# A change to a kernel

A Trainium2 kernel in raw Bass. Each change is traced through the code before it is run; then its result is given, and at the end why.

## The inputs

From the reference program:

~~~python
kernel_name = 'mk_seq_preln_d4_jaxref_r8_83fd7d'
~~~

The reference program's inputs, by name, type and shape:

~~~text
L0_attn_x: float32 [1, 2048, 128]
L0_attn_qkv_w: float32 [128, 384]
L0_attn_qkv_b: float32 [384]
L0_attn_rq_w: float32 [128, 32]
L0_attn_rq_b: float32 [32]
L0_attn_rkv_w: float32 [128, 64]
L0_attn_rkv_b: float32 [64]
L0_attn_rout_w: float32 [32, 128]
L0_attn_rout_b: float32 [128]
L0_attn_out_w: float32 [128, 128]
L0_attn_out_b: float32 [128]
L0_attn_gl_w: float32 [8, 1]
L0_attn_gr_w: float32 [8, 1]
L0_ffn_w_gate: float32 [352, 128]
L0_ffn_w_up: float32 [352, 128]
L0_ffn_w_down: float32 [128, 352]
L1_attn_Wq: float32 [128, 128]
L1_attn_Wk: float32 [128, 128]
L1_attn_Wv: float32 [128, 128]
L1_ffn_rw1: float32 [128, 128]
L1_ffn_rb1: float32 [128]
L1_ffn_rw2: float32 [128, 8]
L1_ffn_rb2: float32 [8]
L1_ffn_we1: float32 [8, 128, 512]
L1_ffn_be1: float32 [8, 512]
L1_ffn_we2: float32 [8, 512, 128]
L1_ffn_be2: float32 [8, 128]
L2_attn_Wq: float32 [128, 128]
L2_attn_Wk: float32 [128, 128]
L2_attn_Wv: float32 [128, 128]
L2_attn_Wo: float32 [128, 128]
L2_attn_q_scale: float32 [16]
L2_attn_k_scale: float32 [16]
L2_ffn_wqkv: float32 [2, 128, 1536]
L2_ffn_q_scale: float32 [2, 64]
L2_ffn_k_scale: float32 [2, 64]
L2_ffn_wo: float32 [2, 512, 128]
L2_ffn_ln_g: float32 [2, 128]
L2_ffn_ln_b: float32 [2, 128]
L2_ffn_w1: float32 [2, 128, 682]
L2_ffn_b1: float32 [2, 682]
L2_ffn_w2: float32 [2, 341, 128]
L2_ffn_b2: float32 [2, 128]
L3_attn_in_proj_w: float32 [772, 128]
L3_attn_conv_w: float32 [512, 4]
L3_attn_conv_b: float32 [512]
L3_attn_dt_bias: float32 [4]
L3_attn_A_log: float32 [4]
L3_attn_D: float32 [4]
L3_attn_norm_w: float32 [256]
L3_attn_out_proj_w: float32 [128, 256]
L3_attn_dec_w: float32 [3, 128]
L3_attn_dec_b: float32 [3]
L3_ffn_router_weight: float32 [128, 16]
L3_ffn_gate_up_proj: float32 [16, 128, 128]
L3_ffn_gate_up_proj_bias: float32 [16, 128]
L3_ffn_down_proj: float32 [16, 64, 128]
L3_ffn_down_proj_bias: float32 [16, 128]
~~~

## The kernel

This version passes the check below. Parts that the changes do not touch are left out, as marked.

~~~python
from contextlib import ExitStack
import numpy as np
import concourse.bass as bass
# ... lines 4 to 9 stand in the diff
P = 128
S = 2048
NT = S // P
CH = 512
NC = S // CH
H = 16
HD = P // H
# ... lines 17 to 24 left out
class Stage:
    def __init__(self, nc, name):
        self.nc, self.name, self.ctx, self.sems = nc, name, ExitStack(), []
    def sb(self, name, shape, dt=F32):
        return self.ctx.enter_context(self.nc.sbuf_tensor(f"{self.name}_{name}", shape, dt))
    def ps(self, name, cols=CH, dt=F32):
        return self.ctx.enter_context(self.nc.psum_tensor(f"{self.name}_{name}", [P, cols], dt))
    def sem(self, name):
        s = self.nc.alloc_semaphore(name=f"{self.name}_{name}")
        self.sems.append(s)
# ... lines 35 to 46 stand in the diff
        self.weights, self.biases, self.head_scales = weights, biases, head_scales
        self.w, self.bqk, self.bvr, self.hs = g.front_w, g.front_bqk, g.front_bvr, g.front_hs
        self.loaded = self.sem("loaded")
        self.count = 16 * (3 + (3 if biases else 0) + (2 if head_scales else 0))
    def load(self, sp):
        for i, a in enumerate(self.weights):
# ... lines 53 to 59 left out
class FirstHead(Stage):
    def __init__(self, nc, name, halves=False):
# ... lines 62 to 68 left out
        self.parts = [[self.sb(f"part{n}{i}", [P, S], BF16) for i in range(3)] for n in ("q", "k")]
        self.pick = self.sb("pick", [HD, 2, 3, P], BF16)
        self.ones_set, self.picks_made, self.picked, self.filled, self.stored = [
            self.sem(n) for n in ("ones_set", "picks_made", "picked", "filled", "stored")]
# ... lines 73 to 109 left out
    def fill(self, act, psF):
# ... lines 111 to 116 left out
class Head:
    def __init__(self, k, i=None, stride=0):
        self.k, self.i, self.stride = k, i, stride
# ... lines 120 to 123 left out
    def count(self, per_head, more=0):
        fixed = self.k * per_head + more
        return fixed if self.i is None else self.i * (self.stride * per_head) + fixed
    def turn(self, per_head, more=0):
        fixed = self.k // 4 * per_head + more
        return fixed if self.i is None else self.i * per_head + fixed
def wait(eng, sem, value):
    if isinstance(value, int) and value <= 0:
        return
    eng.wait_ge(sem, value)
def build_constants(nc, g, x):
    st = Stage(nc, "const")
    made, loaded = st.sem("made"), st.sem("loaded")
    count = [0]
    with st.block() as block:
        @block.sync
        def _(sp):
            sp.dma_start(g.X[:], x[0].rearrange("(t p) d -> p t d", p=P)).then_inc(loaded, 16)
            sp.wait_ge(loaded, 16)
        @block.gpsimd
        def _(pool):
            def chain(ins):
                ins.then_inc(made, 1)
                count[0] += 1
                pool.wait_ge(made, count[0])
            def fill(t, v):
                chain(nc.gpsimd.memset(t, v))
            def keep(t, op, base, cm, step, value, n=P):
                chain(nc.gpsimd.affine_select(out=t, in_=t, compare_op=op, fill=value, base=base,
                                              pattern=[[step, n]], channel_multiplier=cm))
# ... lines 154 to 184 left out
    st = Stage(nc, "storex")
# ... lines 186 to 188 left out
        def _(sp):
            sp.dma_start(out[0].rearrange("(t p) d -> p t d", p=P), g.X[:]).then_inc(stored, 16)
            sp.wait_ge(stored, 16)
    st.close()
def layernorm_transpose(nc, g, name, keep_rows=None, normalise=True, src=None, shifted=False, on_sync=None, on_pool=None):
    st = Stage(nc, name)
    X = g.X if src is None else src
# ... lines 196 to 200 left out
    psT = [st.ps(f"psT{i}") for i in range(2)]
# ... lines 202 to 215 left out
            def _(sp):
                on_sync(sp)
        if on_pool is not None:
            @block.gpsimd
            def _(pool):
                on_pool(pool)
# ... lines 222 to 234 left out
        def _(dve):
            if normalise:
                rows(dve)
            if shifted:
                shift_upper(dve)
# ... lines 240 to 261 left out
    def __init__(self, nc, g, name, shifted=False):
# ... lines 263 to 266 left out
        self.stats_ready, self.moments_ready, self.std_ready, self.rstd_ready, self.xn_ready, self.turned, self.copied, self.upper_copied = [
            self.sem(n) for n in ("stats_ready", "moments_ready", "std_ready", "rstd_ready", "xn_ready", "turned", "copied",
                                  "upper_copied")]
# ... lines 270 to 276 left out
    def root(self, act, first, end):
        act.wait_ge(self.moments_ready, 4 * end)
        self.nc.scalar.activation(self.std[:, 4 * first:4 * end], self.mv[:, 4 * first:4 * end, 1], ACT.Sqrt,
                                  bias=1e-5).then_inc(self.std_ready, 1)
# ... lines 281 to 298 left out
    def copy_out(self, act, psT, c):
        top = P // 2 if self.shifted else P
        act.wait_ge(self.turned, 4 * (c + 1))
        self.nc.scalar.activation(self.g.XnT[0:top, c * CH:(c + 1) * CH], psT[c % 2][0:top, :], ACT.Copy).then_inc(self.copied, 1)
# ... lines 303 to 310 left out
def store_head(eng, g, h, oh, stored, chunks=range(NC)):
# ... lines 312 to 325 left out
    st = Stage(nc, name)
# ... lines 327 to 344 left out
        st.sem(n) for n in ("b_scored", "b_exped", "zeroed", "pv_done", "o_copied")]
# ... lines 346 to 403 left out
            def chain(ins):
                ins.then_inc(split_step, 1)
                steps[0] += 1
                pool.wait_ge(split_step, steps[0])
# ... lines 408 to 563 left out
    st = Stage(nc, name)
# ... lines 565 to 655 left out
            def chain(ins):
                ins.then_inc(split_step, 1)
                steps[0] += 1
                pool.wait_ge(split_step, steps[0])
# ... lines 660 to 792 left out
    pairs, single = [], {}
    for place in range(NT):
        full, rest = divmod(query_block("causal", place), 8)
# ... lines 796 to 801 left out
    for place, kb, n0, n1 in pairs:
# ... lines 803 to 833 left out
    st = Stage(nc, name)
# ... lines 835 to 852 left out
        st.sem(n) for n in ("ones_copied", "v_zeroed", "v_ones_set", "mb_zeroed", "low_set")]
# ... lines 854 to 859 left out
        st.sem(n) for n in ("b_scored", "b_exped", "zeroed", "pv_done", "o_copied")]
# ... lines 861 to 886 left out
        for at, kb, c, low, groups in pieces:
# ... lines 888 to 946 left out
            def chain(ins):
                ins.then_inc(split_step, 1)
                steps[0] += 1
                pool.wait_ge(split_step, steps[0])
# ... lines 951 to 1123 left out
def attention_front(nc, g, name, first, weights, func=None, spread_queries=False):
    st = Stage(nc, name)
# ... lines 1126 to 1129 left out
    parts, stored = first.parts, first.stored
# ... lines 1131 to 1142 left out
        gather = st.sb("gather", [P, P // H, P])
        psN = [st.ps(f"psN{i}") for i in range(2)]
        gathered = st.sem("gather_built")
    def chunk(n):
        return (n % NC, n // NC) if head_scales else (n // 2, n % 2)
    def split(dve, both=range(2)):
# ... lines 1149 to 1289 left out
    st = Stage(nc, name)
    den = g.den
    psD = [st.ps(f"psD{i}") for i in range(4)]
# ... lines 1293 to 1313 left out
    def __init__(self, nc, name, wT, bias_row=None):
        super().__init__(nc, name)
        self.w, self.b = self.sb("w", [P, P]), self.sb("b", [P, P])
        self.wT, self.bias_row, self.loaded = wT, bias_row, self.sem("loaded")
        self.count = 32 if bias_row is not None else 16
# ... lines 1319 to 1322 left out
def project_add(nc, g, name, srcT, weights=None, spread_queries=False, norm=None, add_rows=False, on_sync=None, on_pool=None,
                keep_weights=False):
    st = Stage(nc, name)
    psO = [st.ps(f"psO{i}") for i in range(4)]
    psT = [st.ps(f"psT{i}") for i in range(2 if norm else 0)]
    projected, added, bias_added, rows_added = st.sem("projected"), st.sem("added"), st.sem("bias_added"), st.sem("rows_added")
# ... lines 1329 to 1331 left out
            def _(sp):
                on_sync(sp)
        if on_pool is not None:
            @block.gpsimd
            def _(pool):
                on_pool(pool)
# ... lines 1338 to 1388 left out
NLAT = 64
LH = 4
LD = LH * HD
LCH = S // NLAT
class LatentWeights(Stage):
    def __init__(self, nc, a):
        super().__init__(nc, "latent_w")
        self.rq_w, self.rkv_w, self.rout_w = self.sb("rq_w", [P, LD]), self.sb("rkv_w", [P, 2 * LD]), self.sb("rout_w", [LD, P])
        self.rq_b, self.rk_b, self.rv_b, self.rout_b = [self.sb(*x) for x in (
            ("rq_b", [LD, 1]), ("rk_b", [LD, 1]), ("rv_b", [P, LD]), ("rout_b", [P, 1]))]
        self.gcol, self.a, self.loaded = self.sb("gcol", [P, 2]), a, self.sem("loaded")
# ... lines 1400 to 1409 left out
def latent_mix(nc, g, lw):
    st = Stage(nc, "latent")
    rq_w, rkv_w, rout_w, rq_b, rk_b, rv_b, rout_b, gcol, loaded = (
        lw.rq_w, lw.rkv_w, lw.rout_w, lw.rq_b, lw.rk_b, lw.rv_b, lw.rout_b, lw.gcol, lw.loaded)
# ... lines 1414 to 1423 left out
    mx, den = st.sb("mx", [P, NT * LH]), st.sb("den", [P, NT * LH])
# ... lines 1425 to 1427 left out
    gate = st.sb("gate", [P, S])
# ... lines 1429 to 1440 left out
    with st.block() as block:
# ... lines 1442 to 1505 left out
        def _(act):
# ... lines 1507 to 1509 left out
            for c in range(NC):
                act.wait_ge(rq_projected, c + 1)
                nc.scalar.activation(rqT[:, c * CH:(c + 1) * CH], psB[c][0:LD, :], ACT.Identity,
                                     bias=rq_b[:]).then_inc(rq_ready, 1)
# ... lines 1514 to 1529 left out
        def _(pe):
# ... lines 1531 to 1547 left out
            for n in range(2 * NC):
# ... lines 1549 to 1551 left out
                for i in range(4):
                    src = sc[:, 4 * c + i, 2 * half:2 * half + 2, :].rearrange("p h l -> p (h l)")
                    nc.tensor.transpose(psA[n % 4][:, i * P:(i + 1) * P], src, g.ident[:]).then_inc(transposed, 1)
# ... lines 1555 to 1575 left out
def l0_attn(nc, g, a):
# ... lines 1577 to 1585 left out
    layernorm_transpose(nc, g, "l0a_ln", on_sync=front_w.load)
    attention_front(nc, g, "l0a_front", first, front_w)
    front_w.close()
    window_attention_core(nc, g, "l0a_core", float(1.0 / np.sqrt(HD)), first, bulk_loads)
# ... lines 1590 to 1593 left out
def l1_attn(nc, g, a):
    g.l1_experts = ExpertWeights(nc, a)
    first = FirstHead(nc, "l1a_first", halves=True)
    attention_front(nc, g, "l1a_front", first, g.l1_front)
    g.l1_front.close()
# ... lines 1599 to 1604 stand in the diff
    g.l1_norm.close()
def l2_attn(nc, g, a):
    g.l2_out = OutWeights(nc, "l2a_out_w", a["L2_attn_WoT"])
    first = FirstHead(nc, "l2a_first", halves=True)
    attention_front(nc, g, "l2a_front", first, g.l2_front, func=ACT.Silu, spread_queries=True)
    g.l2_front.close()
    causal_attention_core(nc, g, "l2a_core", 1.0, first, g.l2_out.load)
    attention_normalise(nc, g, "l2a_norm")
    g.l2f = Stage(nc, "l2f")
    g.l2f_weights = LocalWeights(nc, g, g.l2f, a)
    norm = RowNorm(nc, g, "l2f_ln", shifted=True)
    project_add(nc, g, "l2a_out", g.CT, g.l2_out, spread_queries=True, norm=norm, on_sync=g.l2f_weights.load_qkv,
                on_pool=g.l2f_weights.build_masks, keep_weights=True)
    norm.close()
class SplitScores(Stage):
    def __init__(self, nc, name, E, rows):
        super().__init__(nc, name)
        self.E, self.rows, self.pairs, self.K = E, rows, E // 2, 80
        self.WT, self.sel = self.sb("WT", [self.K, S], BF16), self.sb("sel", [96, E // 2, P], BF16)
        self.built = self.sem("built")
    def build(self, nc, pool):
        E, n = self.E, [0]
        v = self.sel[0:E].rearrange("e r m -> e (r m)")
        def chain(ins):
            ins.then_inc(self.built, 1)
            n[0] += 1
            pool.wait_ge(self.built, n[0])
        chain(nc.gpsimd.memset(self.sel[:], 0.0))
        chain(nc.gpsimd.memset(v, 1.0))
        chain(nc.gpsimd.affine_select(out=v, in_=v, compare_op=ALU.is_ge, fill=0.0, base=0,
                                      pattern=[[1, self.pairs * P]], channel_multiplier=-self.rows))
        chain(nc.gpsimd.affine_select(out=v, in_=v, compare_op=ALU.is_ge, fill=0.0, base=self.rows - 1,
                                      pattern=[[-1, self.pairs * P]], channel_multiplier=self.rows))
        for i in (1, 2):
            chain(nc.gpsimd.tensor_copy(self.sel[32 * i:32 * i + E], self.sel[0:E]))
class RouterWeights(Stage):
    def __init__(self, nc, name, E, rw, rb=None, hidden=None):
        super().__init__(nc, name)
        self.rw, self.rb = self.sb("rw", [P, E]), self.sb("rb", [P, E])
        self.w1, self.b1 = self.sb("w1", [P, P]), self.sb("b1", [P, 1])
        self.loaded, self.hidden, self.has_bias = self.sem("loaded"), hidden is not None, rb is not None
        self.loads = [(self.rw[:], rw)]
        if rb is not None:
            self.loads.append((self.rb[:], rb))
        if hidden:
            self.loads += [(self.w1[:], hidden[0]), (self.b1[:], hidden[1])]
# ... lines 1651 to 1657 stand in the diff
        zeroed, p_transposed = st.sem("zeroed"), st.sem("p_transposed")
    rw_s, rb_s, w1, b1, loaded, hidden = weights.rw, weights.rb, weights.w1, weights.b1, weights.loaded, weights.hidden
# ... lines 1660 to 1666 stand in the diff
        st.sem("cleared"), st.sem("hid_done"), st.sem("hid_ready"), st.sem("scored"),
        st.sem("step"), st.sem("exped"), st.sem("transposed"), st.sem("copied"))
    NL = 16 * len(weights.loads)
    with st.block() as block:
        @block.gpsimd
        def _(pool):
            if parts:
                nc.gpsimd.memset(Wp[:], 0.0).then_inc(zeroed, 1)
# ... lines 1675 to 1680 stand in the diff
            if hidden:
                for c in range(NC):
                    nc.tensor.matmul(psH[c][:], w1[:], g.XnT[:, c * CH:(c + 1) * CH], start=True, stop=True).then_inc(hid_done, 1)
            src = hT if hidden else g.XnT
            for t in range(NT):
                if hidden:
                    pe.wait_ge(hid_ready, t // 4 + 1)
                nc.tensor.matmul(psL[:, t * E:(t + 1) * E], src[:, t * P:(t + 1) * P], rw_s[:], start=True, stop=True,
                                 skip_group_check=True).then_inc(scored, 1)
            pe.wait_ge(step, 9)
            if hidden:
                pe.wait_ge(hid_ready, NC)
            for t in range(NT):
                nc.tensor.transpose(psH[t // 4][0:E, t % 4 * P:(t % 4 + 1) * P], g.W[:, t, 0:E], g.ident[:]).then_inc(transposed, 1)
            if parts:
                pe.wait_ge(step, 13)
# ... lines 1697 to 1701 left out
        def _(act):
            if hidden:
                act.wait_ge(loaded, NL)
                for c in range(NC):
                    act.wait_ge(hid_done, c + 1)
                    nc.scalar.activation(hT[:, c * CH:(c + 1) * CH], psH[c][:], ACT.Silu, bias=b1[:]).then_inc(hid_ready, 1)
            act.wait_ge(step, 3)
            nc.scalar.activation(above[:], above[:], ACT.Exp).then_inc(exped, 1)
            for c in range(NC):
                act.wait_ge(transposed, 4 * (c + 1))
                nc.scalar.activation(g.WT[0:E, c * CH:(c + 1) * CH], psH[c][0:E, :], ACT.Copy).then_inc(copied, 1)
# ... lines 1713 to 1717 left out
        def _(dve):
            n = [0]
            def chain(ins):
                ins.then_inc(step, 1)
                n[0] += 1
                dve.wait_ge(step, n[0])
# ... lines 1724 to 1754 left out
class ExpertWeights(Stage):
    E, HID = 8, 512
    J = HID // P
    def __init__(self, nc, a):
        super().__init__(nc, "l1e_w")
        E, HID, J = self.E, self.HID, self.J
        self.w1, self.w2 = self.sb("w1", [P, E, HID]), self.sb("w2", [P, E, J, P])
        self.b1, self.b2 = self.sb("b1", [P, E, J]), self.sb("b2", [E, P])
        self.a, self.loaded = a, self.sem("loaded")
    def load(self, eng):
        a = self.a
        for d, s in ((self.w1[:], a["L1_ffn_we1"].rearrange("e d h -> d e h")),
                     (self.w2[:], a["L1_ffn_we2"].rearrange("e (j p) d -> p e j d", p=P)),
# ... lines 1768 to 1865 stand in the diff
    PR = E // 2
    def __init__(self, nc, a):
        super().__init__(nc, "l3e_w")
        E, I, PR = self.E, self.I, self.PR
        self.gu, self.gub = self.sb("gu", [P, E, 2 * I]), self.sb("gub", [P, PR, 2])
        self.dn, self.dnb = self.sb("dn", [P, PR, P]), self.sb("dnb", [E, P])
        self.a, self.loaded, self.count = a, self.sem("loaded"), 16 * (3 + PR)
    def load(self, sp):
# ... lines 1874 to 1881 left out
def l3_experts(nc, g, ew, parts):
    E, I, PR = ew.E, ew.I, ew.PR
    ALPHA, LIMIT = 1.702, 7.0
    st = Stage(nc, "l3e")
    gu, gub, dn, dnb, loaded = ew.gu, ew.gub, ew.dn, ew.dnb, ew.loaded
    gate = [st.sb(f"gate{i}", [P, CH]) for i in range(3)]
# ... lines 1888 to 1893 left out
    psO = [st.ps(f"psO{i}") for i in range(2)]
# ... lines 1895 to 1898 left out
    with st.block() as block:
        @block.gpsimd
        def _(pool):
            for n in range(len(units)):
# ... lines 1903 to 1905 left out
                nc.gpsimd.tensor_tensor(sg[b][:], sg[b][:], gate[b][:], ALU.mult).then_inc(glu_ready, 1)
# ... lines 1907 to 1909 left out
        def _(pe):
            mm = nc.tensor.matmul
            def inputs(n):
                c, r = units[n]
                xs = g.XnT[:, c * CH:(c + 1) * CH]
# ... lines 1915 to 1919 left out
                mm(psU[n % 2][:], w[:, 1::2], xs, start=True, stop=True).then_inc(in_done, 1)
# ... lines 1921 to 1942 left out
        def _(act):
            def copy_out(c):
                act.wait_ge(down_done, PR * (c + 1))
                nc.scalar.activation(g.CT[:, c * CH:(c + 1) * CH], psO[c % 2][:], ACT.Copy).then_inc(o_ready, 1)
# ... lines 1947 to 1982 left out
    parts = SplitScores(nc, "l3s", 16, GatedExpertWeights.I)
# ... lines 1984 to 1989 left out
FF = 352
# ... lines 1991 to 1998 left out
        self.above = [st.sb(f"{name}above{j}", [P, blocks * QB], BF16) for j in range(7)]
# ... lines 2000 to 2006 left out
    def above_on_act(self, act, j, turn=0):
# ... lines 2008 to 2013 left out
    def block_maxima(self, dve, turn=0):
        dve.wait_ge(self.mag_ready, turn + 1)
        self.nc.vector.tensor_reduce(self.scale[:], self.mag[:], AX.X, ALU.max).then_inc(self.scale_step, 1)
    def scales(self, dve, turn=0):
# ... lines 2018 to 2022 left out
    def divide(self, dve, turn=0):
# ... lines 2024 to 2030 left out
    def add_up(self, pe, out, lo, n, turn=0):
# ... lines 2032 to 2041 left out
    def __init__(self, nc, g, st):
        self.nc, self.g = nc, g
        half, two = st.sb("half", [P, P], BF16), st.sb("two", [P, P], BF16)
        self.step = {0.5: half, 1.0: g.identb, 2.0: two}
        self.minus = st.sb("minus", [P, 7])
    def build(self, dve, built):
        for n, (w, t) in enumerate((x for x in self.step.items() if x[0] != 1.0)):
            self.nc.vector.tensor_scalar(t[:], self.g.identb[:], w, None, ALU.mult).then_inc(built, 1)
        for j in Fp4.ON_ACT:
            self.nc.vector.memset(self.minus[:, j:j + 1], -Fp4.MIDS[j]).then_inc(built, 1)
# ... lines 2052 to 2058 left out
    st = Stage(nc, "l0w")
# ... lines 2060 to 2063 left out
    psT = [st.ps(f"psT{i}") for i in range(5)]
    psQ = [st.ps(f"psQ{i}") for i in range(3)]
    zeroed, loaded, built, summed, signed, multiplied, transposed, copied = [st.sem(n) for n in (
        "zeroed", "loaded", "built", "summed", "signed", "multiplied", "transposed", "copied")]
# ... lines 2068 to 2074 left out
        def _(pool):
            nc.gpsimd.memset(wr[:], 0.0).then_inc(zeroed, 1)
# ... lines 2077 to 2164 left out
    st = Stage(nc, "l0h")
    g.l1_front = FrontWeights(nc, g, "l1a_w", (a["L1_attn_WqT"], a["L1_attn_WkT"], a["L1_attn_WvT"]))
    norm = RowNorm(nc, g, "l1a_ln")
    hid = [st.sb(f"hid{i}", [P, 4, FF]) for i in range(NC)]
# ... lines 2169 to 2174 left out
    psH = st.ps("psH")
    psO = st.ps("psO")
    in_done, silu_ready, hid_ready, summed, signed, multiplied, transposed, copied, out_done, out_added = [st.sem(n) for n in (
        "in_done", "silu_ready", "hid_ready", "summed", "signed", "multiplied", "transposed", "copied", "out_done", "out_added")]
# ... lines 2179 to 2181 left out
        def _(sp):
            g.l1_front.load(sp)
# ... lines 2184 to 2371 left out
def l3_attn(nc, g, a):
    DI, DS, NH, HP, TAPS = 256, 128, 4, 64, 4
# ... lines 2374 to 2379 left out
    loaded = big.sem("loaded")
# ... lines 2381 to 2393 left out
    st = Stage(nc, "l3p")
# ... lines 2395 to 2399 left out
    psD = st.ps("psD")
    u_zeroed, ch_done, u_ready, z_done, z_ready, conv_step, conv_ready, dt_done, sp_step, sp_act, sums_done, built = [
        st.sem(n) for n in ("u_zeroed", "ch_done", "u_ready", "z_done", "z_ready", "conv_step", "conv_ready",
                            "dt_done", "sp_step", "sp_act", "sums_done", "built")]
    with st.block() as block:
        @block.sync
        def _(sp):
            g.l3_experts.load(sp)
# ... lines 2408 to 2465 left out
            def chain(ins):
                ins.then_inc(sp_step, 1)
                n[0] += 1
                dve.wait_ge(sp_step, n[0])
# ... lines 2470 to 2508 left out
    st = Stage(nc, "l3c")
    R = [st.sb(f"R{i}", [P, NH, P]) for i in range(2)]
    E = [st.sb(f"E{i}", [P, NH, P]) for i in range(2)]
# ... lines 2512 to 2523 left out
    psX = [st.ps(f"psX{i}") for i in range(2)]
    psG = [st.ps(f"psG{i}") for i in range(2)]
    psY = [st.ps(f"psY{i}") for i in range(2)]
    loaded, r_ready, pre_done, seg_done, cbm_ready, rows_ready, e_ready, m_ready, x_ready, y_done, s_done, s_step, y_step = [
        st.sem(n) for n in ("loaded", "r_ready", "pre_done", "seg_done", "cbm_ready", "rows_ready", "e_ready", "m_ready",
                            "x_ready", "y_done", "s_done", "s_step", "y_step")]
# ... lines 2530 to 2660 left out
        st2.sem(n) for n in ("scaled", "squared", "rms_step", "t_done", "t_ready", "o_done", "o_added")]
# ... lines 2662 to 2708 left out
BH, BD = 8, 64
BI = BH * BD
# ... lines 2711 to 2719 left out
    base = ((half + np.float32(0.4 * BD)) / np.float32(1.4 * BD)).astype(np.float32)
# ... lines 2721 to 2727 left out
    st = Stage(nc, name)
# ... lines 2729 to 2747 left out
        def _(sp):
            sp.dma_start(gain[:, 0:1], gain_dram).then_inc(loaded, 16)
            sp.dma_start(gain[:, 1:2], bias_dram).then_inc(loaded, 16)
        @block.gpsimd
        def _(pool):
            nc.gpsimd.memset(avg[:], 1.0 / P).then_inc(avg_built, 1)
# ... lines 2754 to 2812 left out
            def root(c):
                act.wait_ge(var_done, c + 1)
                nc.scalar.activation(std[:, 4 * c:4 * c + 4], psV[c % 2][:, 0:4], ACT.Sqrt, bias=1e-5).then_inc(std_ready, 1)
# ... lines 2816 to 2847 left out
            def normalise(c):
                dve.wait_ge(spread, c + 1)
                if c >= 2:
                    dve.wait_ge(out_ready, c - 1)
                nc.vector.tensor_tensor(y[c % 2][:], cen[:, cols(c)], psR[c % 2][:], ALU.mult).then_inc(y_ready, 1)
# ... lines 2853 to 2886 left out
        def _(sp):
            k.load_ffn(sp)
            for t in range(NTAB, NT):
                sp.wait_ge(same_ready, t - NTAB + 1)
                sp.wait_ge(swap_ready, 2 * (t - NTAB + 1))
                k.load_tab(sp, t)
# ... lines 2893 to 2996 left out
def local_attention(nc, g, name, l, k, qT, kT, V, rn, R):
    st = Stage(nc, name)
    NJ = BH // 2
# ... lines 3000 to 3018 left out
        def _(sp):
            k.load_next_qkv(sp)
# ... lines 3021 to 3225 left out
class LocalWeights:
    def __init__(self, nc, g, st, a):
        self.nc, self.g, self.a, self.layer = nc, g, a, 0
        NJ = BH // 2
# ... lines 3230 to 3269 left out
        def chain(ins):
            ins.then_inc(self.masks_built, 1)
            n[0] += 1
            pool.wait_ge(self.masks_built, n[0])
# ... lines 3274 to 3302 left out
        def _(dve):
            nc.vector.tensor_tensor(g.X[:], g.X[:], R[:], ALU.add).then_inc(added, 1)
# ... lines 3305 to 3308 left out
def build(nc, a, out, stages):
# ... lines 3310 to 3312 left out
    def sb(name, shape, dt=F32):
        return ctx.enter_context(nc.sbuf_tensor(name, shape, dt))
# ... lines 3315 to 3353 left out
~~~

## The check

Each version is built for the chip and then run in the instruction-level simulator with its race detector on. The run must end, and the outputs must be finite and agree with the reference within bounds. A version can fail by a data race, a semaphore race, a deadlock, NaN or inf, wrong values, a read of memory that it has not written, or a refusal by the build. The simulator fills memory that was never written with NaN and refuses most reads of bytes that still belong to an earlier tile. The race detector takes semaphore waits and drains, with what follows from them, as order. Queue order serves between TensorE's matmuls and transposes, except in the row-tile case below; on another engine it does not order a compute instruction's write after an earlier compute instruction's read, whatever the distance. It also counts as data races, when nothing orders them, two engines on one PSUM bank and 32-partition quadrant, reads included; two matmuls from different row tiles of one tiling mode into one bank and quadrant; and two Pool instructions in which different Q7 cores both read or both write the same 16 partitions, the cores being counted from each operand's start partition. A wait on an engine's compute instruction covers its earlier compute instructions. Most reads of SBUF or PSUM bytes last written under another tensor's name are refused, padding included.

## Change 1, to the kernel above

~~~diff
--- before.py
+++ after.py
@@ -4,6 +4,7 @@
 from concourse import mybir
 F32 = mybir.dt.float32
 BF16 = mybir.dt.bfloat16
+I32 = mybir.dt.int32
 ALU = mybir.AluOpType
 ACT = mybir.ActivationFunctionType
 AX = mybir.AxisListType
@@ -35,12 +36,13 @@
         return s
     def block(self):
         return self.nc.Block()
-    def close(self, outer=None):
-        self.nc.clear_and_free_semaphores(self.sems + (outer.sems if outer else []))
+    def close(self, *outer):
+        outer = [o for o in outer if o]
+        self.nc.clear_and_free_semaphores(self.sems + [s for o in outer for s in o.sems])
         self.nc.all_engine_barrier()
         self.ctx.close()
-        if outer:
-            outer.ctx.close()
+        for o in outer:
+            o.ctx.close()
 class FrontWeights(Stage):
     def __init__(self, nc, g, name, weights, biases=None, head_scales=None):
         super().__init__(nc, name)
@@ -1599,6 +1601,7 @@
     wide_attention_core(nc, g, "l1a_core", float(1.0 / np.sqrt(np.float32(P))), first, g.l1_experts.load)
     attention_normalise(nc, g, "l1a_norm")
     g.l1_norm = RowNorm(nc, g, "l1f_ln")
+    g.l1_sparse = Dispatch(nc, g)
     g.l1_router = RouterWeights(nc, "l1r_w", 8, a["L1_ffn_rw2"], rb=bcast_row(a["L1_ffn_rb2"], 8),
                                 hidden=(a["L1_ffn_rw1"], col(a["L1_ffn_rb1"])))
     project_add(nc, g, "l1a_out", g.CT, norm=g.l1_norm, add_rows=True, on_sync=g.l1_router.load)
@@ -1651,7 +1654,7 @@
     def load(self, sp):
         for dst, src in self.loads:
             sp.dma_start(dst, src).then_inc(self.loaded, 16)
-def router(nc, g, name, E, weights, parts=None):
+def router(nc, g, name, E, weights, parts=None, sparse=None):
     st = Stage(nc, name)
     if parts:
         Wp, rest, psP = st.sb("Wp", [P, NT, 3, 32], BF16), st.sb("rest", [P, NT, E]), st.ps("psP")
@@ -1660,7 +1663,8 @@
     hT = st.sb("hT", [P, S])
     L = st.sb("L", [P, NT, E])
     gt, above = st.sb("gt", [P, NT, E, E]), st.sb("above", [P, NT, E])
-    rank, mx, den = st.sb("rank", [P, NT, E]), st.sb("mx", [P, NT]), st.sb("den", [P, NT])
+    rank = sparse.rank if sparse else st.sb("rank", [P, NT, E])
+    mx, den = st.sb("mx", [P, NT]), st.sb("den", [P, NT])
     psH = [st.ps(f"psH{i}") for i in range(4)]
     psL = st.ps("psL")
     cleared, hid_done, hid_ready, scored, step, exped, transposed, copied = (
@@ -1675,6 +1679,12 @@
             nc.gpsimd.memset(gt[:], 0.0).then_inc(cleared, 1)
             if parts:
                 parts.build(nc, pool)
+            if sparse:
+                sparse.build(pool)
+        if sparse:
+            @block.sync
+            def _(sp):
+                sparse.store_rows(sp)
         @block.tensor
         def _(pe):
             pe.wait_ge(loaded, NL)
@@ -1768,98 +1778,313 @@
                      (self.b1[:], a["L1_ffn_be1"].rearrange("e (j p) -> p e j", p=P)),
                      (self.b2[:], a["L1_ffn_be2"])):
             eng.dma_start(d, s, allow_slow_non_contiguous=True).then_inc(self.loaded, 16)
-def l1_experts(nc, g, ew, norm, on_sync):
-    E, HID, J = ew.E, ew.HID, ew.J
+class Dispatch(Stage):
+    TILES = 39
+    E, K = 8, 2
+    def __init__(self, nc, g):
+        super().__init__(nc, "l1d")
+        E, NS = self.E, self.K * NT
+        self.nc, self.g = nc, g
+        self.rank = self.sb("rank", [P, NT, E])
+        self.column, self.tile = self.sb("column", [P, P]), self.sb("tile", [P, self.TILES])
+        self.full, self.before = self.sb("full", [P, NT]), self.sb("before", [P, E, E])
+        self.token, self.pad = self.sb("token", [P, NS]), self.sb("pad", [P, 2])
+        self.above, self.ones = self.sb("above", [P, P], BF16), self.sb("ones", [P, P], BF16)
+        self.count = self.sb("count", [P, P + self.TILES + NT + NS + 1], I32)
+        self.x_rows = nc.dram_tensor("l1d_x_rows", [S, P], F32, kind="Internal").ap()
+        self.y_rows = nc.dram_tensor("l1d_y_rows", [self.K * S + P, P], F32, kind="Internal").ap()
+        self.built, self.rows_stored = self.sem("built"), self.sem("rows_stored")
+        self.steps = 0
+    def build(self, pool):
+        nc, E, T, c = self.nc, self.E, self.TILES, self.count
+        def chain(ins):
+            ins.then_inc(self.built, 1)
+            self.steps += 1
+            pool.wait_ge(self.built, self.steps)
+        chain(nc.gpsimd.iota(c[:, 0:P], pattern=[[1, P]], base=0, channel_multiplier=0))
+        chain(nc.gpsimd.iota(c[:, P:P + T], pattern=[[1, T]], base=0, channel_multiplier=0))
+        chain(nc.gpsimd.iota(c[:, P + T:P + T + NT], pattern=[[P, NT]], base=0, channel_multiplier=0))
+        chain(nc.gpsimd.iota(c[:, P + T + NT:P + T + NT + 2 * NT], pattern=[[P, 2 * NT]], base=0, channel_multiplier=1))
+        chain(nc.gpsimd.iota(c[:, P + T + 3 * NT:P + T + 3 * NT + 1], pattern=[[1, 1]], base=self.K * S, channel_multiplier=1))
+        chain(nc.gpsimd.tensor_copy(self.column[:], c[:, 0:P]))
+        chain(nc.gpsimd.tensor_copy(self.tile[:], c[:, P:P + T]))
+        chain(nc.gpsimd.tensor_copy(self.full[:], c[:, P + T:P + T + NT]))
+        chain(nc.gpsimd.tensor_copy(self.token[:], c[:, P + T + NT:P + T + 3 * NT]))
+        chain(nc.gpsimd.tensor_copy(self.pad[:, 0:1], c[:, P + T + 3 * NT:P + T + 3 * NT + 1]))
+        chain(nc.gpsimd.tensor_scalar(self.pad[:, 1:2], self.pad[:, 0:1], -1.0, None, ALU.mult))
+        chain(nc.gpsimd.memset(self.ones[:], 1.0))
+        chain(nc.gpsimd.memset(self.before[:], 1.0))
+        chain(nc.gpsimd.affine_select(out=self.before[:], in_=self.before[:], compare_op=ALU.is_ge, fill=0.0, base=-1,
+                                      pattern=[[1, E], [-1, E]], channel_multiplier=0))
+        chain(nc.gpsimd.affine_select(out=self.above[:], in_=self.ones[:], compare_op=ALU.is_ge, fill=0.0, base=-1,
+                                      pattern=[[1, P]], channel_multiplier=-1))
+    def store_rows(self, sp):
+        sp.dma_start(self.x_rows.rearrange("(t p) d -> p t d", p=P), self.g.norm_rows[:]).then_inc(self.rows_stored, 16)
+def l1_experts(nc, g, ew, norm, on_sync, sparse):
+    E, HID, J, T, K = ew.E, ew.HID, ew.J, sparse.TILES, sparse.K
+    NS, NX, NY, NH = K * NT, 6, 4, 2
     st = Stage(nc, "l1e")
     w1, w2, b1, b2, loaded = ew.w1, ew.w2, ew.b1, ew.b2, ew.loaded
-    h = [st.sb(f"h{i}", [P, J, CH]) for i in range(2)]
-    wc = st.sb("wc", [P, 4, E])
-    psH = [st.ps(f"psH{i}") for i in range(4)]
+    w1_all, w2_all = w1[:].rearrange("p e h -> p (e h)"), w2[:].rearrange("p e j d -> p (e j d)")
+    chosen, among = st.sb("chosen", [P, E, NT], BF16), st.sb("among", [P, K, NT, E])
+    prod = st.sb("prod", [P, T * J * E])
+    gate, number, more = st.sb("gate", [P, NS]), st.sb("number", [P, E]), st.sb("more", [P, E, NT])
+    tiles, ahead, begin = st.sb("tiles", [P, E]), st.sb("ahead", [P, E, E]), st.sb("begin", [P, E])
+    place = st.sb("place", [P, E, NT])
+    slot, low, high = [st.sb(n, [P, NS], I32) for n in ("slot", "low", "high")]
+    slotf, lowf, highf = [st.sb(n, [P, NS]) for n in ("slotf", "lowf", "highf")]
+    where, what = st.sb("where", [P, NS, P]), st.sb("what", [P, NS, 3, T])
+    row, source, target = st.sb("row", [P, T], I32), st.sb("source", [P, T], I32), st.sb("target", [P, T], I32)
+    shift, weight = st.sb("shift", [P, T]), st.sb("weight", [P, T])
+    reached, only, expert = st.sb("reached", [P, T, E]), st.sb("only", [P, T, E]), st.sb("expert", [P, T], I32)
+    order, bias = st.sb("order", [P, T]), st.sb("bias", [P, T, J])
+    xs = [st.sb(f"xs{i}", [P, P]) for i in range(NX)]
+    xT = [st.sb(f"xT{i}", [P, P]) for i in range(3)]
+    w1_now = [st.sb(f"w1_now{i}", [P, HID]) for i in range(2)]
+    h = [st.sb(f"h{i}", [P, J, P]) for i in range(NH)]
+    ys = [st.sb(f"ys{i}", [P, P]) for i in range(NY)]
+    back = st.sb("back", [P, K, NT, P])
+    psD, psR = st.ps("psD"), st.ps("psR")
+    psX = [st.ps(f"psX{i}") for i in range(2)]
+    psH = [st.ps(f"psH{i}") for i in range(2)]
     psO = [st.ps(f"psO{i}") for i in range(2)]
-    psT = [st.ps(f"psT{i}") for i in range(2)]
-    hid_done, hid_ready, out_done, out_added = [st.sem(n) for n in ("hid_done", "hid_ready", "out_done", "out_added")]
-    UH, UO = E * J, E + 1
+    picked, gated, counted, placed, step, high_matched, where_ready, what_ready, tabled, listed, expert_ready, bias_ready = [
+        st.sem(n) for n in ("picked", "gated", "counted", "placed", "step", "high_matched", "where_ready", "what_ready", "tabled", "listed",
+                            "expert_ready", "bias_ready")]
+    gathered = [st.sem(f"gathered{i}") for i in range(NX)]
+    scattered = [st.sem(f"scattered{i}") for i in range(NY)]
+    turned, xT_ready, w1_ready, hid_done, hid_ready, out_done, y_ready, bias_done, added = [
+        st.sem(n) for n in ("turned", "xT_ready", "w1_ready", "hid_done", "hid_ready", "out_done", "y_ready", "bias_done", "added")]
+    fetched = [st.sem(f"fetched{c}") for c in range(NC)]
+    def all_scattered(eng):
+        for i in range(NY):
+            eng.wait_ge(scattered[i], 16 * len(range(i, T, NY)))
+    def fetch(eng, c):
+        y = sparse.y_rows[0:K * S, :].rearrange("(k t p) d -> p k t d", k=K, p=P)
+        for k in range(K):
+            eng.dma_start(back[:, k, 4 * c:4 * c + 4, :], y[:, k, 4 * c:4 * c + 4, :]).then_inc(fetched[c], 16)
     with st.block() as block:
         @block.sync
         def _(sp):
             on_sync(sp)
+            all_scattered(sp)
+            for c in (0, 2):
+                fetch(sp, c)
+        @block.gpsimd
+        def _(pool):
+            pool.wait_ge(sparse.built, sparse.steps)
+            pool.wait_ge(gated, 1)
+            for k in range(K):
+                pool.wait_ge(high_matched, k + 1)
+                part = slice(k * NT, (k + 1) * NT)
+                nc.gpsimd.tensor_tensor(what[:, part, 1, :], what[:, part, 0, :],
+                                        sparse.token[:, part].unsqueeze(2).broadcast_to([P, NT, T]), ALU.mult)
+                nc.gpsimd.tensor_tensor(what[:, part, 2, :], what[:, part, 0, :],
+                                        gate[:, part].unsqueeze(2).broadcast_to([P, NT, T]), ALU.mult).then_inc(what_ready, 1)
+            def gather(n):
+                if n >= NX:
+                    pool.wait_ge(turned, n - NX + 1)
+                nc.gpsimd.indirect_dma_start(xs[n % NX][:], None, sparse.x_rows, bass.IndirectOffsetOnAxis(ap=source[:, n:n + 1], axis=0)
+                                             ).then_inc(gathered[n % NX], 16)
+            def scatter(n):
+                pool.wait_ge(y_ready, n + 1)
+                nc.gpsimd.indirect_dma_start(sparse.y_rows, bass.IndirectOffsetOnAxis(ap=target[:, n:n + 1], axis=0), ys[n % NY][:], None
+                                             ).then_inc(scattered[n % NY], 16)
+            pool.wait_ge(sparse.rows_stored, 16)
+            pool.wait_ge(listed, 1)
+            for n in range(NX):
+                gather(n)
+            pool.wait_ge(listed, 2)
+            for n in range(T):
+                scatter(n)
+                if n + NX < T:
+                    gather(n + NX)
         @block.tensor
         def _(pe):
-            def hid(c, e, xs):
+            mm = nc.tensor.matmul
+            pe.wait_ge(sparse.built, sparse.steps)
+            pe.wait_ge(picked, 1)
+            mm(psD[:, E * NT:2 * E * NT], sparse.ones[:], chosen[:].rearrange("p e t -> p (e t)"), start=True, stop=True,
+               skip_group_check=True).then_inc(counted, 1)
+            mm(psD[:, 0:E * NT], sparse.above[:], chosen[:].rearrange("p e t -> p (e t)"), start=True, stop=False, skip_group_check=True)
+            later = psD[:, 0:E * NT].rearrange("p (e t) -> p e t", e=E)
+            for t in range(NT - 1):
+                ins = mm(later[:, :, t + 1:NT], sparse.ones[:], chosen[:, :, t:t + 1].broadcast_to([P, E, NT - 1 - t]), start=False,
+                         stop=t == NT - 2, skip_group_check=True)
+            ins.then_inc(placed, 1)
+            for n in range(NS):
+                if n % NT == 0:
+                    pe.wait_ge(where_ready, n // NT + 1)
+                    pe.wait_ge(what_ready, n // NT + 1)
+                ins = mm(psR[:, 0:3 * T], where[:, n, :], what[:, n].rearrange("p i t -> p (i t)"), start=n == 0, stop=n == NS - 1)
+            ins.then_inc(tabled, 1)
+            def turn(n):
+                pe.wait_ge(gathered[n % NX], 16 * (n // NX + 1))
+                if n >= 2:
+                    pe.wait_ge(xT_ready, n - 1)
+                nc.tensor.transpose(psX[n % 2][:, 0:P], xs[n % NX][:], g.ident[:]).then_inc(turned, 1)
+            def hid(n):
+                pe.wait_ge(xT_ready, n + 1)
+                if n >= 2:
+                    pe.wait_ge(hid_ready, J * (n - 1))
+                pe.wait_ge(w1_ready, n + 1)
                 for j in range(J):
-                    n = e * J + j
-                    wait(pe, hid_ready, c.count(UH, n - 3))
-                    nc.tensor.matmul(psH[j][:], w1[:, e, j * P:(j + 1) * P], xs, start=True, stop=True).then_inc(hid_done, 1)
-            def outp(c, e):
-                wait(pe, hid_ready, c.count(UH, e * J + J))
-                wait(pe, out_added, c.count(UO, e - 1))
+                    mm(psH[n % 2][:, j * P:(j + 1) * P], w1_now[n % 2][:, j * P:(j + 1) * P], xT[n % 3][:], start=True, stop=True,
+                       skip_group_check=True).then_inc(hid_done, 1)
+            def outp(n):
+                off = nc.tensor.value_load(expert[0:1, n:n + 1], min_val=0, max_val=(E - 1) * HID)
+                pe.wait_ge(hid_ready, J * (n + 1))
+                if n >= 2:
+                    pe.wait_ge(y_ready, n - 1)
+                for j in range(J):
+                    ins = mm(psO[n % 2][:, 0:P], h[n % NH][:, j, :], w2_all[:, bass.ds(off + j * P, P)], start=j == 0, stop=j == J - 1)
+                ins.then_inc(out_done, 1)
+            pe.wait_ge(loaded, 64)
+            pe.wait_ge(expert_ready, 1)
+            turn(0)
+            turn(1)
+            hid(0)
+            for n in range(T):
+                if n + 2 < T:
+                    turn(n + 2)
+                if n + 1 < T:
+                    hid(n + 1)
+                outp(n)
+            pe.wait_ge(hid_ready, J * T)
+            for c in range(NC):
+                if c == 2:
+                    pe.wait_ge(y_ready, T)
+                out = (psH + psO)[c]
                 for t in range(4):
-                    for j in range(J):
-                        ins = nc.tensor.matmul(psO[e % 2][:, t * P:(t + 1) * P], h[e % 2][:, j, t * P:(t + 1) * P],
-                                               w2[:, e, j, :], start=j == 0, stop=j == J - 1, skip_group_check=True)
-                ins.then_inc(out_done, 1)
-            def chunk(c, xs, c_static):
-                hid(c, 0, xs)
-                for e in range(E):
-                    if e + 1 < E:
-                        hid(c, e + 1, xs)
-                    outp(c, e)
-            pe.wait_ge(loaded, 64)
+                    q = 4 * c + t
+                    ins = mm(out[:, t * P:(t + 1) * P], g.WT[0:E, q * P:(q + 1) * P], b2[:], start=True, stop=True, skip_group_check=True)
+                ins.then_inc(bias_done, 1)
             for c in range(NC):
-                chunk(Head(c), g.XnT[:, c * CH:(c + 1) * CH], c)
-                wait(pe, out_added, c * UO + E - 1)
-                for t in range(4):
-                    q = c * 4 + t
-                    ins = nc.tensor.matmul(psO[0][:, t * P:(t + 1) * P], g.WT[0:E, q * P:(q + 1) * P], b2[:],
-                                           start=True, stop=True, skip_group_check=True)
-                ins.then_inc(out_done, 1)
-                if c + 1 < NC:
-                    wait(pe, out_added, (c + 1) * UO)
-            for c in range(NC):
-                norm.turn(pe, psT, c)
+                norm.turn(pe, psX, c)
         @block.scalar
         def _(act):
-            act.wait_ge(loaded, 64)
+            act.wait_ge(bias_ready, 1)
+            for n in range(T):
+                for j in range(J):
+                    act.wait_ge(hid_done, J * n + j + 1)
+                    if j == 0 and n >= NH:
+                        act.wait_ge(out_done, n - NH + 1)
+                    nc.scalar.activation(h[n % NH][:, j, :], psH[n % 2][:, j * P:(j + 1) * P], ACT.Silu,
+                                         bias=bias[:, n, j:j + 1]).then_inc(hid_ready, 1)
+            all_scattered(act)
+            for c in (1, 3):
+                fetch(act, c)
+            norm.root(act, 0, 2)
+            norm.root(act, 2, NC)
             for c in range(NC):
-                for e in range(E):
-                    for j in range(J):
-                        wait(act, hid_done, c * UH + e * J + j + 1)
-                        if j == 0:
-                            wait(act, out_done, c * UO + e - 1 if e >= 2 else c * UO)
-                        nc.scalar.activation(h[e % 2][:, j, :], psH[j][:], ACT.Silu, bias=b1[:, e, j:j + 1]).then_inc(hid_ready, 1)
-            norm.root(act, 0, NC - 1)
-            norm.root(act, NC - 1, NC)
-            for c in range(NC):
-                norm.copy_out(act, psT, c)
+                norm.copy_out(act, psX, c)
         @block.vector
         def _(dve):
+            tt, reduce = nc.vector.tensor_tensor, nc.vector.tensor_reduce
+            steps = [0]
+            def chain(ins):
+                ins.then_inc(step, 1)
+                steps[0] += 1
+                dve.wait_ge(step, steps[0])
+            nc.vector.tensor_scalar(chosen[:], sparse.rank[:].rearrange("p t e -> p e t"), 1.5, None, ALU.is_lt).then_inc(picked, 1)
+            for k in range(K):
+                ins = nc.vector.tensor_scalar(among[:, k], sparse.rank[:], float(k), None, ALU.is_equal)
+            chain(ins)
+            pairs = prod[:, 0:NS * E].rearrange("p (k t e) -> p k t e", k=K, t=NT)
+            chain(tt(pairs, among[:], g.W[:, :, 0:E].unsqueeze(1).broadcast_to([P, K, NT, E]), ALU.mult))
+            reduce(gate[:], prod[:, 0:NS * E].rearrange("p (n e) -> p n e", e=E), AX.X, ALU.add).then_inc(gated, 1)
+            dve.wait_ge(gated, 1)
+            dve.wait_ge(sparse.built, sparse.steps)
+            dve.wait_ge(counted, 1)
+            chain(reduce(number[:], psD[:, E * NT:2 * E * NT].rearrange("p (e t) -> p e t", e=E), AX.X, ALU.add))
+            chain(tt(more[:], number[:].unsqueeze(2).broadcast_to([P, E, NT]), sparse.full[:].unsqueeze(1).broadcast_to([P, E, NT]),
+                     ALU.is_gt))
+            chain(reduce(tiles[:], more[:], AX.X, ALU.add))
+            chain(tt(ahead[:], tiles[:].unsqueeze(1).broadcast_to([P, E, E]), sparse.before[:], ALU.mult))
+            chain(reduce(begin[:], ahead[:], AX.X, ALU.add))
+            dve.wait_ge(placed, 1)
+            chain(nc.vector.scalar_tensor_tensor(out=place[:], in0=begin[:].unsqueeze(2).broadcast_to([P, E, NT]), scalar=float(P),
+                                                 in1=psD[:, 0:E * NT].rearrange("p (e t) -> p e t", e=E), op0=ALU.mult, op1=ALU.add))
+            chain(tt(pairs, among[:], place[:].rearrange("p e t -> p t e").unsqueeze(1).broadcast_to([P, K, NT, E]), ALU.mult))
+            chain(reduce(slotf[:], prod[:, 0:NS * E].rearrange("p (n e) -> p n e", e=E), AX.X, ALU.add))
+            chain(nc.vector.tensor_copy(slot[:], slotf[:]))
+            nc.vector.tensor_scalar(low[:], slot[:], P - 1, None, ALU.bitwise_and)
+            chain(nc.vector.tensor_scalar(high[:], slot[:], 7, None, ALU.logical_shift_right))
+            nc.vector.tensor_copy(lowf[:], low[:])
+            chain(nc.vector.tensor_copy(highf[:], high[:]))
+            for k in range(K):
+                part = slice(k * NT, (k + 1) * NT)
+                tt(what[:, part, 0, :], sparse.tile[:].unsqueeze(1).broadcast_to([P, NT, T]),
+                   highf[:, part].unsqueeze(2).broadcast_to([P, NT, T]), ALU.is_equal).then_inc(high_matched, 1)
+                tt(where[:, part, :], sparse.column[:].unsqueeze(1).broadcast_to([P, NT, P]),
+                   lowf[:, part].unsqueeze(2).broadcast_to([P, NT, P]), ALU.is_equal).then_inc(where_ready, 1)
+            chain(tt(reached[:], begin[:].unsqueeze(1).broadcast_to([P, T, E]), sparse.tile[:].unsqueeze(2).broadcast_to([P, T, E]),
+                     ALU.is_le))
+            chain(reduce(order[:], reached[:], AX.X, ALU.add))
+            nc.vector.tensor_scalar(expert[:], order[:], float(HID), float(-HID), ALU.mult, ALU.add).then_inc(expert_ready, 1)
+            dve.wait_ge(tabled, 1)
+            chain(nc.vector.tensor_copy(row[:], psR[:, T:2 * T]))
+            nc.vector.tensor_scalar(source[:], row[:], S - 1, None, ALU.bitwise_and).then_inc(listed, 1)
+            chain(nc.vector.scalar_tensor_tensor(out=shift[:], in0=psR[:, 0:T], scalar=sparse.pad[:, 1:2], in1=row[:], op0=ALU.mult,
+                                                 op1=ALU.add))
+            nc.vector.tensor_scalar(target[:], shift[:], sparse.pad[:, 0:1], None, ALU.add).then_inc(listed, 1)
+            chain(nc.vector.tensor_copy(weight[:], psR[:, 2 * T:3 * T]))
+            chain(tt(only[:, :, 0:E - 1], reached[:, :, 0:E - 1], reached[:, :, 1:E], ALU.subtract))
+            chain(nc.vector.tensor_copy(only[:, :, E - 1:E], reached[:, :, E - 1:E]))
+            dve.wait_ge(loaded, 64)
+            chain(tt(prod[:].rearrange("p (t j e) -> p t j e", t=T, j=J), only[:].unsqueeze(2).broadcast_to([P, T, J, E]),
+                     b1[:].rearrange("p e j -> p j e").unsqueeze(1).broadcast_to([P, T, J, E]), ALU.mult))
+            reduce(bias[:], prod[:].rearrange("p (t j e) -> p t j e", t=T, j=J), AX.X, ALU.add).then_inc(bias_ready, 1)
+            def lay_x(n):
+                dve.wait_ge(turned, n + 1)
+                if n >= 3:
+                    dve.wait_ge(hid_done, J * (n - 2))
+                nc.vector.tensor_copy(xT[n % 3][:], psX[n % 2][:, 0:P]).then_inc(xT_ready, 1)
+            def weigh(n):
+                dve.wait_ge(out_done, n + 1)
+                if n >= NY:
+                    dve.wait_ge(scattered[n % NY], 16 * (n // NY))
+                nc.vector.tensor_scalar(ys[n % NY][:], psO[n % 2][:, 0:P], weight[:, n:n + 1], None, ALU.mult).then_inc(y_ready, 1)
+            def lay_w1(n):
+                off = nc.vector.value_load(expert[0:1, n:n + 1], min_val=0, max_val=(E - 1) * HID)
+                if n >= 2:
+                    dve.wait_ge(hid_done, J * (n - 1))
+                nc.vector.tensor_copy(w1_now[n % 2][:], w1_all[:, bass.ds(off, HID)]).then_inc(w1_ready, 1)
+            dve.wait_ge(expert_ready, 1)
+            lay_w1(0)
+            lay_x(0)
+            lay_w1(1)
+            lay_x(1)
+            for n in range(T):
+                if n + 2 < T:
+                    lay_x(n + 2)
+                weigh(n)
+                if n + 2 < T:
+                    lay_w1(n + 2)
+            sums = [0]
+            def add(c, other):
+                x = g.X[:, 4 * c:4 * c + 4, :].rearrange("p t d -> p (t d)")
+                tt(x, x, other, ALU.add).then_inc(added, 1)
+                sums[0] += 1
             for c in range(NC):
-                for e in range(E):
-                    if c == NC - 1 and e == E - 1:
-                        norm.normalise(dve, 0, NC - 1)
-                    wait(dve, out_done, c * UO + e + 1)
-                    if e + c:
-                        wait(dve, out_added, c * UO + e)
-                    for t in range(4):
-                        q = 4 * c + t
-                        ins = nc.vector.scalar_tensor_tensor(
-                            out=g.X[:, q, :], in0=psO[e % 2][:, t * P:(t + 1) * P], scalar=g.W[:, q, e:e + 1],
-                            in1=g.X[:, q, :], op0=ALU.mult, op1=ALU.add)
-                    ins.then_inc(out_added, 1)
-                wait(dve, out_done, (c + 1) * UO)
-                wait(dve, out_added, c * UO + E)
-                x = g.X[:, 4 * c:4 * c + 4, :].rearrange("p t d -> p (t d)")
-                nc.vector.tensor_tensor(x, x, psO[0][:], ALU.add).then_inc(out_added, 1)
-                wait(dve, out_added, (c + 1) * UO)
+                dve.wait_ge(bias_done, c + 1)
+                add(c, (psH + psO)[c][:])
+            for c in range(NC):
+                dve.wait_ge(fetched[c], 16 * K)
+                for k in range(K):
+                    dve.wait_ge(added, sums[0])
+                    add(c, back[:, k, 4 * c:4 * c + 4, :].rearrange("p t d -> p (t d)"))
+                dve.wait_ge(added, sums[0])
                 norm.moments(dve, c)
-            norm.normalise(dve, NC - 1, NC)
-    st.close(ew)
+                if c % 2:
+                    norm.normalise(dve, c - 1, c + 1)
+    st.close(sparse, ew)
 def l1_ffn(nc, g, a):
-    router(nc, g, "l1r", 8, g.l1_router)
+    router(nc, g, "l1r", 8, g.l1_router, sparse=g.l1_sparse)
     g.l2_norm = RowNorm(nc, g, "l2a_ln")
     scales = [a[n].unsqueeze(1).unsqueeze(2).broadcast_to([H, HD, 1]) for n in ("L2_attn_q_scale", "L2_attn_k_scale")]
     g.l2_front = FrontWeights(nc, g, "l2a_w", (a["L2_attn_WqT"], a["L2_attn_WkT"], a["L2_attn_WvT"]), head_scales=scales)
-    l1_experts(nc, g, g.l1_experts, g.l2_norm, g.l2_front.load)
+    l1_experts(nc, g, g.l1_experts, g.l2_norm, g.l2_front.load, g.l1_sparse)
     g.l2_norm.close()
 class GatedExpertWeights(Stage):
     E, I = 16, 64
~~~

### Trace

1. Hunks in order.
- `I32` is added.
- `Stage.close(*outer)` frees several outer stages; earlier calls pass one or none.
- `l1_attn` builds `g.l1_sparse = Dispatch(nc, g)` before `RouterWeights`.
- `router` takes `sparse`. `rank` becomes `sparse.rank`, Pool runs `sparse.build`, and SP runs `sparse.store_rows` into the DRAM tensor `x_rows`.
- `Dispatch` is new: rank, count, column, tile, full, token, pad, before, above and ones, two DRAM tensors, and semaphores `built` and `rows_stored`.
- `l1_experts` is rewritten: PSUM psD, psR, psX x2, psH x2, psO x2, with row gathers, row scatters, per-tile weight offsets and a final fetch.
- `st.close(sparse, ew)` replaces `st.close(ew)`, and `l1_ffn` passes the new object.

2. `close`: `outer = [o for o in outer if o]` drops None. The semaphores of all stages are cleared, the barrier runs, then the contexts close. A call with one stage behaves as before. `sparse` is not freed anywhere printed before `st.close(sparse, ew)`. This closes.

3. PSUM count in `l1_experts`: 1+1+2+2+2 = 8 tensors. `ps` defaults to CH=512 fp32, which is one 2 KiB bank, so all eight banks are used and none is exceeded. In SBUF the large additions are `where` 32*128*4 = 16384 bytes, `what` 32*3*39*4 = 14976, `back` 16384 and `prod` 4992, while two 8 KiB `h` buffers leave. The global total cannot be formed from the printed lines.

4. `Dispatch.build`: the count columns are P + 39 + 16 + 32 + 1. The slices are 0:128, 128:167, 167:183, 183:215 and 215:216, so every column read by a copy was written by an iota. Each Pool instruction is chained on `built`. `above` is written entirely by affine_select from `ones`, which was memset before. No unwritten read appears here.

5. Does `rank` survive until `l1_experts`? It belongs to `sparse`, not to the router stage, and its writer in the router is in left-out lines. The tensor name stays the same and the stage barrier lies between. `g.norm_rows` is stored by SP in the router; its writer is left out. Gathers wait on `rows_stored` at 16, so the DRAM write precedes the DRAM read.

6. Capacity: 2*2048 = 4096 selections fill 32 tiles, and eight experts add at most 7 partial tiles, giving 39 = TILES. `more` counts t with number > 128*t, which is the ceiling of number/128. `begin` is the sum of earlier experts' tiles. `expert` = 512*order - 512, from 0 to 3584, which matches `max_val=(E - 1) * HID`. `w2_all` steps J*P = 512 per expert as well. The indexing is right.

7. Row lists: token = 128*n + p, with n = k*16 + t, so target = token = k*2048 + 128*t + p and `& 2047` gives the source. For a filled slot psR[:,0:T] is 1, shift = row - pad, and target = row. For an empty slot target = pad = 4096 + p, inside the 4224 rows. Within one scatter the targets are distinct. This closes.

8. The first PE and DVE contact is on psD. PE issues:
`mm(psD[:, E * NT:2 * E * NT], ... ).then_inc(counted, 1)`, columns 128:256, and directly after it `mm(psD[:, 0:E * NT], sparse.above[:], ...)`, columns 0:128, then 15 accumulating matmuls, the last with `ins.then_inc(placed, 1)`. No PE wait stands between them.
DVE does `dve.wait_ge(counted, 1)` and then `reduce(number[:], psD[:, E * NT:2 * E * NT]...)`. It waits on `placed` only five chained steps later.

9. Is this ordered anyway? The wait on `counted` covers only the first matmul and whatever precedes it. The `above` matmul comes after it. For order, either PE would wait for DVE's read or DVE would wait for `placed` before it. PE's next wait is `where_ready`, after all the psD matmuls. Neither direction exists. The columns differ, but both accesses lie in one 2 KiB bank and in all four quadrants. The Trainium skill's page "PSUM — Partial Sum Buffer" says that a TensorE write and a VectorE read on the same bank and quadrant at once collide even at disjoint columns, and that the guard must be per bank. The check counts it as a data race. This is a fault on every schedule as far as ordering goes, because the edge is simply absent.

10. A second place of the same kind: `hid(n)` issues four matmuls to `psH[n % 2][:, j * P:(j + 1) * P]`, each with `.then_inc(hid_done, 1)`. At n=0, ACT waits `hid_done` for `J * n + j + 1` = 1 and reads columns 0:128 of psH[0], while PE may be writing columns 128:256 of that bank for j=1. Before the change each j had its own bank, `psH[j]`. At n=20 the values are 81 to 84 on psH[0]; at n=38, 153 to 156. The lack of order is identical for each tile.

11. The other banks: `turn(n)` writes psX[n%2] after `xT_ready` n-1, which is the copy of tile n-2. `outp(n)` writes psO[n%2] after `y_ready` n-1, which is the read of tile n-2, and DVE reads it only after the last j's `out_done`. psR is read by DVE only after `tabled`. These are all guarded per bank.

12. Does anything stop earlier, such as a hang? The DVE start needs no wait: `picked` is raised at once, PE then raises `counted`, and `gated` is DVE's own. `what_ready` needs Pool, which waits on `gated` and on `high_matched` k+1, raised by DVE before `where_ready`. In the tile loop, DVE's `weigh(0)` needs `out_done` 1. PE reaches it after turn(2), whose `xT_ready` 1 was given by `lay_x(0)`, and hid(1), which needs `xT_ready` 2 and `w1_ready` 2, both issued before the loop. Pool scatter(0) follows `y_ready` 1, and gather(6) waits `turned` 1. No cycle is seen.

13. Buffer reuse: xT[n%3] is rewritten after `hid_done` 4(n-2), which covers tile n-3. w1_now is rewritten after 4(n-1), tile n-2. ys uses one semaphore per slot, 16*(n//4). h[n%2] is rewritten after `out_done` n-1. xs slots wait for `turned`. All of these close. Fetches follow `all_scattered`, with counts 10, 10, 10 and 9 times 16.

14. Operand legality: the bitwise and shift operations are int32 in and int32 out on DVE. Pool's compute operands are all in SBUF. The mixed int32/fp32 inputs of the `shift` instruction carry no pointer dtype conflict, as there is one pointer scalar. In the fp32 matmuls both operands are fp32, and in the bf16 ones both are bf16. No refusal shows in the printed lines.

15. Weighing: the arithmetic and the slot counts hold up, and a build refusal is only a residual risk from unseen totals. The psD read behind `counted` is met first, with no order against the following TensorE writes in that bank. The psH reads repeat the fault later. The forecast is a data race from a PSUM bank conflict.

Verdict before the run: it fails with a data race (chance of passing: 4 in 100).

### Result

The version failed with a data race.

~~~text
PsumBankConflict: PSUM bank conflict (core 0): DVE READ(l1e_psD) and the earlier PE WRITE(l1e_psD) both use PSUM bank 0, partitions 0-31, and nothing orders them: the earlier instruction is PE instruction #9689 and engine DVE is only synchronized with PE instructions through #9673.
Prior Instruction I-21045 :  PE Matmult out=[dt.float32@l1e_psD_set+15:[[512, 128], [16, 8]]] in=[dt.bfloat16@l1e_chosen_set+14:[[128, 128], [16, 8]], dt.bfloat16@l1d_ones_set:[[128, 128], [1, 128]]] start_tensor_calc=False stop_tensor_calc=True tile_size=(128, 128) tile_position=(0, 0)  update:S[l1e_placed]++1
Current Instruction I-23347 : DVE TensorReduce wait:S[l1e_counted]>=1 out=[dt.float32@l1e_number_set:[[8, 128], [1, 8]]] in=[dt.float32@l1e_psD_set+128:[[512, 128], [16, 8], [1, 16]]] op=AluOpType.add axis=AxisListType.X  update:S[l1e_step]++1
~~~

## Trying a fix

Steps 8 and 9 found this fault: the reduce into `number`, released by `counted` (PE through #9673), meets PE #9689, the accumulating matmul that raises `placed`, in psD's bank 0. Step 10's psH reads are the same slip. Both reads must wait for the bank's last matmul.

~~~diff
--- before.py
+++ after.py
@@ -1967,5 +1967,5 @@
             for n in range(T):
                 for j in range(J):
-                    act.wait_ge(hid_done, J * n + j + 1)
+                    act.wait_ge(hid_done, J * (n + 1))
                     if j == 0 and n >= NH:
                         act.wait_ge(out_done, n - NH + 1)
@@ -1997,4 +1997,5 @@
             dve.wait_ge(sparse.built, sparse.steps)
             dve.wait_ge(counted, 1)
+            dve.wait_ge(placed, 1)
             chain(reduce(number[:], psD[:, E * NT:2 * E * NT].rearrange("p (e t) -> p e t", e=E), AX.X, ALU.add))
             chain(tt(more[:], number[:].unsqueeze(2).broadcast_to([P, E, NT]), sparse.full[:].unsqueeze(1).broadcast_to([P, E, NT]),
~~~

`placed` rises on the last psD matmul, and no PE instruction before it waits for the delayed reduce. For psH, `hid(n)` raises `hid_done` to J * (n + 1) without a wait between its four matmuls, and tile n + 2 already waits for all reads of tile n. No cycle or space is added. The remaining risk is a later fault in left-out lines, such as the norm's counts or the memory total, that the early stop hid. Chance of passing: 85 in 100.

The patched version failed with a data race.

~~~text
RaceCondition: Single-core race (core 0)
WRITE(l1d_y_rows) without proper synchronization with prior op WRITE(l1d_y_rows) that updates l1e_scattered0 to 16, but this WRITE only waited on l1e_scattered0 >= 0 since its last clear or decrement (12 increments before that are not counted). Both are SDMA packets (numbered per (queue, engine) ring, over the whole run, in the order their producers registered them): prior is packet #6 on SWDGE queue 0 (qPoolDynamic) engine 11; current is packet #8 on SWDGE queue 0 (qPoolDynamic) engine 11: same ring (engine 11), but no packet from #6 up to (not including) #8 carries DMB or WB, and a bit on th [cut]
[cut]
~~~

### A second try, on top of the first

The run no longer reports the PSUM conflict; another fault that it hid now shows. Counting the printed Pool loop, gathers 0 to 5 would be packets #0 to #5, scatter(0) #6, gather(6) #7 and scatter(1) #8 on this ring. Scatter(0) brings `scattered0` to 16, but `scatter(n)` waits only for `y_ready`. Both write `y_rows`, and a ring orders no write after an earlier write. The message is cut and gives no addresses. Real overlaps occur: empty slots in different tiles target row 4096 + p. In this patch each scatter therefore waits for its predecessor's full count; that orders all older scatters too.

~~~diff
--- before.py
+++ after.py
@@ -1889,4 +1889,6 @@
             def scatter(n):
                 pool.wait_ge(y_ready, n + 1)
+                if n >= 1:
+                    pool.wait_ge(scattered[(n - 1) % NY], 16 * ((n - 1) // NY + 1))
                 nc.gpsimd.indirect_dma_start(sparse.y_rows, bass.IndirectOffsetOnAxis(ap=target[:, n:n + 1], axis=0), ys[n % NY][:], None
                                              ).then_inc(scattered[n % NY], 16)
~~~

Scatter n - 1 is the ((n - 1) // NY + 1)th on its semaphore, so the count names its completion. The next increment of that semaphore comes from scatter n + 3, issued after this wait. The predecessor is already issued, so the wait makes no cycle, and no space is added. Gathers write separate `xs` slots already guarded by `turned`. Left-out norm counts and the final fetch remain the main risk, a modest one. Chance of passing: 83 in 100.

The patched version passed the check.

The run with the first patch no longer reported `psD`; the version with both patches passes, but was not run on a chip. The `psH` hunk was never tested alone. The scatter wait orders more than the data needs: full tiles write distinct rows, and the shared padding rows are never fetched. It gives up overlap between scatters and holds the later gathers behind it. Numbering packet #8 as scatter(1) assumes no earlier Pool DMA in left-out lines.

## Why change 1 failed

The deciding rule for `psD` is stated by the check and by the Trainium skill's page on PSUM: guard by bank and quadrant, not by address. Before the change there was no `psD`, and each j had its own bank `psH[j]`.

The second fault is between DRAM writes. Within one ring a later packet's write is not ordered after an earlier write, and nothing is ordered across engines. Before the change the results were added into `g.X` on DVE, with `out_added` waits, and no scatter existed.

For the PSUM fault a chip is exposed too: the page reports PSUM_COLLISION and wrong read data for such overlaps even at disjoint columns. This kernel was not run on one.

The trace in hindsight. The forecast was right. Steps 8 and 9 decided it, and the message names their pair.

Step 7 is right that "Within one scatter the targets are distinct", but its "This closes." does not follow, because distinctness within one scatter does not cover several. The run with the first patch showed that the check objects to two writes of `y_rows`; its message is cut and does not say which rows it takes to overlap. The overlap that the code itself gives is in the padding rows: `fetch` reads only `y_rows[0:K * S, :]`, so their order does not reach the output.

Step 10's `psH` race is real by the same bank rule, but no message shows it. The patched version closes it by letting ACT wait for all J matmuls of a tile.

Step 5 rested on left-out lines for `rank` and `norm_rows`.

To carry over. When one PSUM bank holds two results in separate columns of the same quadrant, check that the semaphore a reader waits on covers every TensorE write issued into that bank and quadrant up to the next PE wait that depends on the read, not just the columns read. For several DMAs that write one DRAM tensor, distinct rows within each one are not enough: check also that the DMAs write distinct rows from each other, or that completion waits order them.
